# A change to a kernel

A Trainium2 kernel in raw Bass. Each change is traced through the code before it is run; then its result is given, and at the end why.

## The inputs

From the reference program:

~~~python
kernel_name = 'mk_adj_preln_d4_adj_r2_6e7de7'
~~~

The reference program's inputs, by name, type and shape:

~~~text
x: float32 [1354, 256]
adj: float32 [1354, 1354]
L0_gnn_t: float32 [1]
L0_gnn_weight: float32 [256, 256]
L1_gnn_W1: float32 [256, 64]
L1_gnn_W2: float32 [64, 64]
L1_gnn_W3: float32 [256, 64]
L1_gnn_U1: float32 [2, 256, 256]
L1_gnn_U2: float32 [2, 256, 256]
L1_gnn_U3: float32 [2, 256, 256]
L1_gnn_gamma: float32 [256]
L1_gnn_beta: float32 [256]
L2_gnn_Wq: float32 [256, 2048]
L2_gnn_Wk: float32 [256, 2048]
L2_gnn_Wv: float32 [256, 2048]
L2_gnn_Wout: float32 [2048, 256]
L3_gnn_W_sa: float32 [256, 256]
L3_gnn_a_sa: float32 [1, 512]
L3_gnn_W_gcnb: float32 [256, 256]
L3_gnn_b_gcnb: float32 [256]
L3_gnn_Wa: float32 [1, 512]
L3_gnn_ba: float32 [1]
L3_gnn_Wb: float32 [1, 512]
L3_gnn_bb: float32 [1]
~~~

## The kernel

This version passes the check below. Parts that the changes do not touch are left out, as marked.

~~~python
import numpy as np
import concourse.bass as bass
from concourse import mybir
from contextlib import ExitStack
N, D, HEADS, D_ATTN, STEPS = 1354, 256, 8, 64, 2
P = 128
T = -(-N // P)
KD = D // P
ROWS = [min(P, N - t * P) for t in range(T)]
BANK = 512
CHUNKS = [(c * BANK, min(BANK, N - c * BANK)) for c in range(-(-N // BANK))]
QUADS = [range(4 * b, min(4 * b + 4, T)) for b in range(len(CHUNKS))]
LN_EPS = 1e-5
P_NUC = 0.9
MASKED = -1e6
SPAN = float(np.log(N / (1 - P_NUC)) + 0.05)
SEARCH = 24
FAST = (9, 11)
HN = (N + HEADS - 2 + HEADS - 1) // HEADS
# ... lines 20 to 26 stand in the diff
def graph_layers(nc, x_in, adj, t_gate, W0, W1, W2, W3, U1, U2, U3, gamma, beta, Wq, Wk, Wv, Wout,
                 W_sa, a_sa, W_g, b_g, Wa, ba, Wb, bb, out):
    ctx = ExitStack()
    with ctx:
        def sb(name, cols):
            return ctx.enter_context(nc.sbuf_tensor(name, [P, cols], fp32))
        def sem(name):
            return ctx.enter_context(nc.semaphore(name))
        slot_a = sb("slot_a", T * N)
        slot_b = sb("slot_b", T * N)
        slot_x = sb("slot_x", T * D)
        slot_h = sb("slot_h", T * 257)
        slot_t = sb("slot_t", KD * N)
        slot_v = sb("slot_v", T * 260)
        slot_k = sb("slot_k", KD * PADDED)
        slot_p = sb("slot_p", 2 * T * P)
        slot_u = sb("slot_u", 12 * D)
        slot_w = sb("slot_w", 1024)
# ... lines 45 to 52 left out
        h = slot_h[:, 0:T * D].rearrange("p (t d) -> p t d", t=T)
        hT = slot_t[:, :].rearrange("p (k n) -> p k n", k=KD)
        v = slot_v[:, 0:T * D].rearrange("p (t d) -> p t d", t=T)
        pT = slot_p[:, :].rearrange("p (s k n) -> p s k n", s=2, k=T)
        rings = tmp[:, :].rearrange("p (r d) -> p r d", r=4)
        qwT = slot_k[0:D_ATTN, 0:N]
        kT1 = slot_k[0:D_ATTN, N:2 * N]
        q1T = slot_p[0:D_ATTN, 0:N]
        junk = slot_p[:, 0:N]
        junk_a = slot_p[:, N:2 * N]
        u1 = slot_u[:, 0:4 * D].rearrange("p (k s d) -> p k s d", k=KD, s=STEPS)
        u2 = slot_u[:, 4 * D:8 * D].rearrange("p (k s d) -> p k s d", k=KD, s=STEPS)
        u3 = slot_u[:, 8 * D:12 * D].rearrange("p (k s d) -> p k s d", k=KD, s=STEPS)
        w0 = slot_w[:, 0:2 * D].rearrange("p (k d) -> p k d", k=KD)
        w1 = slot_w[:, 512:640].rearrange("p (k d) -> p k d", k=KD)
        w3 = slot_w[:, 640:768].rearrange("p (k d) -> p k d", k=KD)
# ... lines 69 to 84 stand in the diff
        hs = slot_h[:, :].rearrange("p (t d) -> p t d", t=T)
        hg = slot_v[:, :].rearrange("p (t d) -> p t d", t=T)
        w_s = slot_u[:, N:N + 2 * 257].rearrange("p (k d) -> p k d", k=KD)
        w_c = slot_u[:, N + 514:N + 514 + 2 * 260].rearrange("p (k d) -> p k d", k=KD)
        left = slot_u[:, 0:N]
        z = slot_k[:, 0:2 * N].rearrange("p (s n) -> p s n", s=2)
        a_left = slot_w[:, 0:D]
        a_right = slot_w[:, D:2 * D]
        bg_b = slot_w[:, 2 * D:3 * D]
        dot_junk = slot_w[:, 3 * D:4 * D]
        w_rep = ab[:, 0:2 * P].rearrange("p (k d) -> p k d", k=KD)
        conv = slot_p[:, 0:T * D].rearrange("p (t d) -> p t d", t=T)
        at = [0]
        def table(cols):
            at[0] += cols
            return small[:, at[0] - cols:at[0]]
# ... lines 101 to 104 left out
        top, neg_top, total, goal, low, cand, mass, good = (table(T) for _ in range(8))
        kept, kept_inv, above, cut, quota, down_to = (table(T) for _ in range(6))
        top8, sum8 = (table(8 * T).rearrange("p (t s) -> p t s", t=T) for _ in range(2))
        ones_row, flags, flags_all = table(1), table(2), table(2)
        flags_int = table(2).bitcast(mybir.dt.int32)
        steps = table(SEARCH)
        step_now = table(1)
        ts, one_minus_ts = table(1), table(1)
        right, gate_a, gate_b, den = table(T), table(T), table(T), table(T)
        ba_b, bb_b, w_left = table(1), table(1), table(KD)
# ... lines 115 to 136 stand in the diff
        s_sup, s_sup_taken, s_mix0, s_x0 = (sem(n) for n in ("support", "support_taken", "layer0_product", "x0"))
        s_sums, s_inv, s_s_ready = (sem(n) for n in ("sums", "inv", "s_ready"))
        s_proj, s_proj_taken = sem("l1_proj"), sem("l1_proj_taken")
        s_logit, s_top, s_exp = sem("logits"), sem("top"), sem("exp")
        s_a_rows, s_kept_inv = sem("a_rows"), sem("kept_inv")
        s_a_tr, s_pt_act, s_pt_dve = sem("a_transposed"), sem("pT_act"), sem("pT_dve")
# ... lines 143 to 149 stand in the diff
        s_htr, s_hpt_act, s_hpt_dve = sem("head_tr"), sem("head_pT_act"), sem("head_pT_dve")
        s_hinv, s_pv, s_x_add = sem("head_inv"), sem("pv"), sem("x_added")
        s_unbias, s_l3w, s_l3proj, s_l3proj_taken = sem("unbiased"), sem("l3_w"), sem("l3_proj"), sem("l3_proj_taken")
        s_left, s_left_taken = sem("left"), sem("left_taken")
        s_z, s_e, s_edge = sem("z"), sem("edge_exp"), sem("edge")
        s_conv, s_conv_taken, s_gate = sem("conv"), sem("conv_taken"), sem("gate")
        s_gat, s_mixed, s_sig, s_done = sem("gat"), sem("mixed"), sem("sigmoid"), sem("done")
        s_dve, s_act_passed, s_pool = sem("dve_chain"), sem("act_passed"), sem("pool_chain")
        s_halve, s_cut, s_halve_on, s_cut_on, s_tied = (
            [sem(f"{n}_step{i}") for i in range(STEPS)] for n in ("halve", "cut", "halve_on", "cut_on", "tied"))
        s_flags, s_flags_all = sem("flags"), sem("flags_all")
        s_x_final, s_hg, s_dve_passed = sem("x_final"), sem("hg"), sem("dve_passed")
# ... lines 162 to 164 left out
        def col_tiles(w):
            return w.rearrange("(k p) d -> p k d", p=P)
        TL, RL = T - 1, ROWS[-1]
        DIFFUSED = 6 + 4 * T
# ... lines 169 to 176 left out
        def _(sp):
            sp.dma_start(x[:, 0:TL, :], rows_of(x_in, 0, TL)).then_inc(s_x_in, 16)
            sp.wait_ge(s_x_pad, 1)
            sp.dma_start(x[0:RL, TL, :], x_in[TL * P:N, :]).then_inc(s_x_in, 16)
            sp.dma_start(w0, col_tiles(W0)).then_inc(s_w_in, 16)
# ... lines 182 to 185 left out
            sp.dma_start(rows_b[0:RL, TL, :], adj[TL * P:N, :]).then_inc(s_adj_in[2], 16)
            sp.dma_start(ts, t_gate.partition_broadcast(P)).then_inc(s_w_in, 16)
            sp.dma_start(w1, col_tiles(W1)).then_inc(s_w_in, 16)
            sp.dma_start(w3, col_tiles(W3)).then_inc(s_w_in, 16)
            sp.dma_start(w2, W2).then_inc(s_w_in, 16)
            for u, src in ((u1, U1), (u2, U2), (u3, U3)):
                for s in range(STEPS):
                    sp.dma_start(u[:, :, s, :], col_tiles(src[s, :, :])).then_inc(s_u_in, 16)
# ... lines 194 to 196 left out
            sp.dma_start(rows_of(y_dram, 0, TL), x[:, 0:TL, :]).then_inc(s_x_out, 16)
            sp.dma_start(y_dram[TL * P:N, :], x[0:RL, TL, :]).then_inc(s_x_out, 16)
            sp.wait_ge(s_step, DIFFUSED)
            sp.dma_start(adjT[:, 0:TL, :], rows_of(adj, 0, TL)).then_inc(s_adj_again, 16)
            sp.dma_start(adjT[0:RL, TL, :], adj[TL * P:N, :]).then_inc(s_adj_again, 16)
            sp.wait_ge(s_x_out, 32)
            sp.wait_ge(s_step, DIFFUSED + T)
# ... lines 204 to 216 stand in the diff
            for j, (w, half) in enumerate(((Wa, 0), (Wb, 0), (Wa, 1), (Wb, 1))):
                src = w[0, half * D:(half + 1) * D].rearrange("(k p a) -> p k a", p=P, a=1)
                for kd in range(KD):
                    sp.dma_start(w_c[:, kd, D + j:D + j + 1], src[:, kd, :]).then_inc(s_l3_in, 16)
            sp.dma_start(a_left, a_sa[0, 0:D].partition_broadcast(P)).then_inc(s_l3_in, 16)
            sp.dma_start(a_right, a_sa[0, D:2 * D].partition_broadcast(P)).then_inc(s_l3_in, 16)
            sp.dma_start(bg_b, b_g.partition_broadcast(P)).then_inc(s_l3_in, 16)
            sp.dma_start(ba_b, ba.partition_broadcast(P)).then_inc(s_l3_in, 16)
            sp.dma_start(bb_b, bb.partition_broadcast(P)).then_inc(s_l3_in, 16)
            for t in range(T):
                sp.wait_ge(s_done, t + 1)
                sp.dma_start(out[t * P:t * P + ROWS[t], :], x[0:ROWS[t], t, :]).then_inc(s_out, 16)
            sp.wait_ge(s_out, 16 * T)
        @block.gpsimd
        def _(pool):
# ... lines 232 to 236 left out
            nc.gpsimd.memset(x[:, TL, :], 0.0).then_inc(s_x_pad, 1)
            link(nc.gpsimd.memset(ident[:, :], 0.0))
            nc.gpsimd.affine_select(out=ident[:, :], in_=ident[:, :], compare_op=ALU.not_equal, fill=1.0, base=0,
                                    pattern=[[-1, P]], channel_multiplier=1).then_inc(s_ident, 1)
# ... lines 241 to 246 left out
            def any_row(s):
                pool.wait_ge(s_flags, s + 1)
                nc.gpsimd.partition_all_reduce(flags_all, flags, P, bass.bass_isa.ReduceOp.max).then_inc(s_flags_all, 1)
            pool.wait_ge(s_x_out, 32)
            n = 0
            for stage in range(6):
                for t in range(T):
# ... lines 254 to 256 left out
                    nc.gpsimd.tensor_tensor(y[0:ROWS[t], t, :], (y if stage else h)[0:ROWS[t], t, :],
                                            rings[0:ROWS[t], n % 4, :], ALU.add).then_inc(s_y_add, 1)
# ... lines 259 to 261 left out
                if stage == 4:
                    pool.wait_ge(s_y_add, n)
                    pool.wait_ge(s_adj_again, 32)
                    for k in range(T):
                        r = ROWS[k]
                        for c, w in CHUNKS:
                            part = adjT[0:r, k, c:c + w]
# ... lines 269 to 272 left out
                    pool.sem_inc(s_bias, 1)
# ... lines 274 to 276 left out
            for t in range(T):
                nc.gpsimd.tensor_tensor(h[0:ROWS[t], t, :], h[0:ROWS[t], t, :], beta_b[0:ROWS[t], :],
                                        ALU.add).then_inc(s_y_add, 1)
            for t in range(T):
                r = ROWS[t]
                pool.wait_ge(s_sig, t + 1)
                nc.gpsimd.tensor_tensor(x[0:r, t, :], x[0:r, t, :], conv[0:r, t, :], ALU.add).then_inc(s_done, 1)
        @block.tensor
        def _(pe):
            def transpose_rows(q, src, ready, base):
                for b, quad in enumerate(QUADS):
                    pe.wait_ge(ready, base + quad[-1] + 1)
                    for kd in range(KD):
                        for i, t in enumerate(quad):
                            last = nc.tensor.transpose(bank(2 * b + kd)[:, i * P:i * P + ROWS[t]],
                                                       src[0:ROWS[t], t, kd * P:(kd + 1) * P],
# ... lines 293 to 300 stand in the diff
                                            start=(k == 0), stop=(k == T - 1))
                return last
            def times_hT(dst, w, t):
                for kd in range(KD):
                    last = nc.tensor.matmul(dst, hT[:, kd, t * P:t * P + ROWS[t]], w[:, kd, :],
                                            start=(kd == 0), stop=(kd == KD - 1))
                return last
# ... lines 308 to 311 left out
            for b, quad in enumerate(QUADS):
# ... lines 313 to 359 left out
            def step_done(last):
                last.then_inc(s_step, 1)
# ... lines 362 to 366 left out
            def attention_step(s, rhs):
                def product(t):
# ... lines 369 to 371 left out
                    dst = bank(step_bank(), D, ROWS[t])
# ... lines 373 to 376 left out
                for t in range(T):
                    pe.wait_ge(s_a_rows, T * s + t + 1)
                    for b, quad in enumerate(QUADS):
# ... lines 380 to 383 left out
                        last.then_inc(s_a_tr, 1)
# ... lines 385 to 390 left out
            for kd in range(KD):
                for c0, cw in CHUNKS:
                    dst = bank(step_bank(), cw)
                    for k in range(T):
                        last = nc.tensor.matmul(dst, h[0:ROWS[k], k, kd * P:(kd + 1) * P],
                                                adjT[0:ROWS[k], k, c0:c0 + cw], start=(k == 0), stop=(k == T - 1))
# ... lines 397 to 404 left out
                    step_done(times_adjT(bank(step_bank(), D, ROWS[t]), v, t))
            attention_step(0, h)
            transpose_rows(2, v, s_step_taken, DIFFUSED - 2 * T)
            wait_hT(2)
            for t in range(T):
                step_done(times_hT(bank(step_bank(), 2 * D, ROWS[t]), u3.rearrange("p k s d -> p k (s d)"), t))
            project_qk(1)
# ... lines 412 to 469 stand in the diff
                                last = nc.tensor.transpose(
                                    bank(3 + b)[0:ROWS[k], j * P:j * P + ROWS[i]],
                                    att[0:ROWS[i], i % 2, k * P:k * P + ROWS[k]], ident[0:ROWS[i], 0:ROWS[i]])
# ... lines 473 to 491 stand in the diff
            pe.wait_ge(s_x_add, 1 + HEADS * T)
            transpose_rows(4, h, s_h_rows, 3 * T)
            wait_hT(4)
            u = 0
            for b, quad in enumerate(QUADS):
                pe.wait_ge(s_unbias, quad[-1] + 1)
                for k in range(T):
                    if u >= 6:
                        pe.wait_ge(s_adjT_act if u % 2 == 0 else s_adjT_dve, (17 if u % 2 == 0 else 16) + (u - 6) // 2 + 1)
                    for i, t in enumerate(quad):
# ... lines 502 to 534 left out
        def _(act):
            def norm_rows(n):
# ... lines 537 to 541 left out
                for t in range(T):
                    nc.scalar.activation(h[:, t, :], x[:, t, :], ACT.Relu, bias=nmean[:, t:t + 1],
                                         scale=rstd[:, t:t + 1]).then_inc(s_h_rows, 1)
            def take_hT(q):
                for b, (c0, cw) in enumerate(CHUNKS):
                    act.wait_ge(s_tr, 6 * q + 2 * b + 2)
                    nc.scalar.activation(hT[:, 1, c0:c0 + cw], bank(2 * b + 1, cw), ACT.Copy).then_inc(s_hT_act, 1)
# ... lines 549 to 551 left out
            for b, (c0, cw) in enumerate(CHUNKS):
                for k in range(T):
                    if u % 2 == 0:
                        act.wait_ge(s_adj_tr, u + 1)
                        nc.scalar.activation(adjT[0:ROWS[k], k, c0:c0 + cw], bank(u % 8, cw, ROWS[k]),
                                             ACT.Copy).then_inc(s_adjT_act, 1)
                    u += 1
            for t in range(T):
                act.wait_ge(s_sup, t + 1)
                nc.scalar.activation(v[0:ROWS[t], t, :], bank(t % 8, D, ROWS[t]), ACT.Copy).then_inc(s_sup_taken, 1)
# ... lines 562 to 573 left out
            def take_qk(s):
                for first, dst in ((0, q1T), (3, kT1), (0, qwT)):
                    for c, (c0, cw) in enumerate(CHUNKS):
                        n = 9 * s + (0 if dst is q1T else 3 if dst is kT1 else 6) + c
                        act.wait_ge(s_proj, n + 1)
                        nc.scalar.activation(dst[:, c0:c0 + cw], bank(first + c, cw, D_ATTN),
                                             ACT.Copy).then_inc(s_proj_taken, 1)
# ... lines 581 to 588 left out
            parts = [0]
            def part(src, scale, r):
                if parts[0] >= 4:
                    act.wait_ge(s_y_add, parts[0] - 3)
                parts[0] += 1
                nc.scalar.activation(rings[0:r, (parts[0] - 1) % 4, :], src, ACT.Copy,
                                     scale=scale).then_inc(s_part, 1)
            def next_step():
                act.wait_ge(s_step, taken[0] + 1)
# ... lines 598 to 601 left out
            for kd in range(KD):
                for c0, cw in CHUNKS:
                    b = next_step()
                    nc.scalar.activation(hT[:, kd, c0:c0 + cw], bank(b, cw), ACT.Copy).then_inc(s_step_taken, 1)
            act.wait_ge(s_inv, 1)
            for inv in (row_inv, col_inv):
                for t in range(T):
# ... lines 609 to 611 left out
                    nc.scalar.activation(v[0:r, t, :], psum[0:r, b * BANK + D:b * BANK + 2 * D], ACT.Copy,
                                         scale=inv[0:r, t:t + 1]).then_inc(s_step_taken, 1)
# ... lines 614 to 617 left out
            def take_pT(s, t):
                i = T * s + t
                act.wait_ge(s_a_tr, 3 * i + 3)
# ... lines 621 to 626 left out
                nc.scalar.activation(pT[0:RL, t % 2, TL, 0:r], bank(b0 + 2)[0:RL, 2 * P:2 * P + r],
                                     ACT.Copy).then_inc(s_pt_act, 1)
            def attention(s):
                def product(t):
# ... lines 631 to 633 left out
                    if s == 0:
                        nc.scalar.activation(v[0:r, t, :], bank(b, D, r), ACT.Copy,
                                             scale=kept_inv[0:r, t:t + 1]).then_inc(s_step_taken, 1)
# ... lines 637 to 645 left out
            take_hT(2)
            for t in range(T):
                r = ROWS[t]
                b = next_step()
                part(bank(b, D, r), 1.0, r)
                nc.scalar.activation(v[0:r, t, :], psum[0:r, b * BANK + D:b * BANK + 2 * D],
                                     ACT.Copy).then_inc(s_step_taken, 1)
            take_qk(1)
            exps(1)
# ... lines 655 to 672 stand in the diff
                        act.wait_ge(s_neg, a * T + (t + 1))
                        nc.scalar.activation(att[0:r, t % 2, :], att[0:r, t % 2, :], ACT.Exp,
                                             bias=neg_top[0:r, t:t + 1],
                                             accum_out=total[0:r, t:t + 1]).then_inc(s_hexp, 1)
# ... lines 677 to 689 stand in the diff
            norm_rows(4)
            take_hT(4)
            u = 0
            for b, (c0, cw) in enumerate(CHUNKS):
                for k in range(T):
                    if u % 2 == 0:
                        act.wait_ge(s_adj_tr, 33 + u + 1)
                        nc.scalar.activation(adjT3[0:ROWS[k], k, c0:c0 + cw], bank(u % 6, cw, ROWS[k]),
                                             ACT.Copy).then_inc(s_adjT_act, 1)
                    u += 1
            for c, (c0, cw) in enumerate(CHUNKS):
                act.wait_ge(s_left, c + 1)
                nc.scalar.activation(left[:, c0:c0 + cw], bank(c, cw), ACT.Copy).then_inc(s_left_taken, 1)
            for t in range(T):
                act.wait_ge(s_l3proj, t + 1)
                r = ROWS[t]
                nc.scalar.activation(hg[0:r, t, :], bank((4, 6)[t % 2] + 1, 260, r), ACT.Copy).then_inc(s_hg, 1)
            for k in range(T):
                act.wait_ge(s_z, k + 1)
                nc.scalar.activation(edge[0:ROWS[k], k, :], z[0:ROWS[k], k % 2, :], ACT.Exp,
                                     scale=-1.0).then_inc(s_e, 1)
# ... lines 711 to 718 left out
        def _(dve):
# ... lines 720 to 724 left out
            def norm_stats(n, ready, count):
# ... lines 726 to 732 left out
                nc.vector.tensor_scalar(var_eps, mean_var[:, :, 1], LN_EPS, None, ALU.add).then_inc(s_ln_var, 1)
                dve.wait_ge(s_ln_std, n + 1)
                link(nc.vector.reciprocal(rstd, std))
                nc.vector.scalar_tensor_tensor(out=nmean, in0=mean_var[:, :, 0], scalar=-1.0, in1=rstd,
                                               op0=ALU.mult, op1=ALU.mult).then_inc(s_ln_coef, 1)
            def take_hT(q):
                for b, (c0, cw) in enumerate(CHUNKS):
                    dve.wait_ge(s_tr, 6 * q + 2 * b + 1)
                    nc.vector.tensor_copy(hT[:, 0, c0:c0 + cw], bank(2 * b, cw)).then_inc(s_hT_dve, 1)
# ... lines 742 to 744 left out
            for b, (c0, cw) in enumerate(CHUNKS):
                for k in range(T):
                    if u % 2:
                        dve.wait_ge(s_adj_tr, u + 1)
                        nc.vector.tensor_copy(adjT[0:ROWS[k], k, c0:c0 + cw],
                                              bank(u % 8, cw, ROWS[k])).then_inc(s_adjT_dve, 1)
# ... lines 751 to 759 left out
            for t in range(T):
                r = ROWS[t]
                dve.wait_ge(s_mix0, t + 1)
                nc.vector.scalar_tensor_tensor(out=x[0:r, t, :], in0=bank(t % 8, D, r), scalar=ts[0:r, :],
                                               in1=x[0:r, t, :], op0=ALU.mult, op1=ALU.add).then_inc(s_x0, 1)
# ... lines 765 to 771 left out
            for k in range(T):
                r = ROWS[k]
                dst = adjT[0:r, k, k * P:k * P + r]
# ... lines 775 to 777 left out
            def tops(s):
                for t in range(T):
# ... lines 780 to 783 left out
                    nc.vector.tensor_scalar(neg_top[0:r, t:t + 1], top[0:r, t:t + 1], -1.0, None,
                                            ALU.mult).then_inc(s_top, 1)
            def halve(s, first, count, done):
                with dve.Fori(0, count) as i:
                    base = i * (T + 5)
                    nc.vector.tensor_copy(step_now, steps[:, bass.ds(i + first, 1)]).then_inc(done, 1)
                    dve.wait_ge(done, base + 1)
                    nc.vector.scalar_tensor_tensor(out=cand, in0=low, scalar=step_now, in1=low,
                                                   op0=ALU.mult, op1=ALU.add).then_inc(done, 1)
                    dve.wait_ge(done, base + 2)
                    for t in range(T):
                        r = ROWS[t]
                        if t >= 2:
                            dve.wait_ge(done, base + (t + 1))
# ... lines 798 to 801 left out
                    dve.wait_ge(done, base + (T + 2))
# ... lines 803 to 807 left out
                    dve.wait_ge(done, base + (T + 5))
            def threshold(halvings, done):
# ... lines 810 to 816 left out
                for t in range(T):
                    r = ROWS[t]
                    part = (junk, junk_a)[t % 2]
# ... lines 820 to 880 left out
            def attention(s):
                def keep(t):
                    r = ROWS[t]
                    nc.vector.scalar_tensor_tensor(
                        out=rows_b[0:r, t, :], in0=rows_b[0:r, t, :], scalar=cut[0:r, t:t + 1], in1=rows_b[0:r, t, :],
                        op0=ALU.is_ge, op1=ALU.mult, accum_out=kept[0:r, t:t + 1]).then_inc(s_a_rows, 1)
# ... lines 887 to 889 left out
                for t in range(T):
# ... lines 891 to 895 left out
                    dve.wait_ge(s_a_tr, 3 * i + 2)
# ... lines 897 to 908 left out
            for t in range(T):
                last = nc.vector.tensor_scalar(x[:, t, :], x[:, t, :], rstd[:, t:t + 1], nmean[:, t:t + 1],
                                               ALU.mult, ALU.add)
            link(last)
            dve.wait_ge(s_gb_in, 32)
            for t in range(T):
                r = ROWS[t]
                last = nc.vector.tensor_tensor(x[0:r, t, :], x[0:r, t, :], gamma_b[0:r, :], ALU.mult)
            link(last)
            dve.wait_ge(s_y_add, 7 * T)
            for t in range(T):
# ... lines 920 to 936 stand in the diff
                        r = ROWS[i]
                        dve.wait_ge(s_hexp, a * T + (i + 1))
                        nc.vector.reciprocal(kept_inv[0:r, i:i + 1], total[0:r, i:i + 1]).then_inc(s_hinv, 1)
                        nc.vector.scalar_tensor_tensor(out=att[0:r, i % 2, :], in0=bias[0:r, i, :], scalar=MASKED / 2,
                                                       in1=att[0:r, i % 2, :], op0=ALU.is_gt,
                                                       op1=ALU.mult).then_inc(s_masked, 1)
                    if t < T:
                        r = ROWS[t]
                        own_wait(dve, s_qk, a * T + (t + 1), s_dve_passed)
                        nc.vector.tensor_tensor_reduce(out=att[0:r, t % 2, :], in0=psum[0:r, 0:N], in1=bias[0:r, t, :],
# ... lines 947 to 961 stand in the diff
                        dve.wait_ge(s_pv, a * T + (i + 1))
                        dve.wait_ge(s_hinv, a * T + (i + 1))
                        dve.wait_ge(s_x_add, a * T + (i + 1))
                        nc.vector.scalar_tensor_tensor(out=x[0:r, i, :], in0=bank(6 + i % 2, D, r),
# ... lines 966 to 971 stand in the diff
            norm_stats(4, s_x_add, 1 + HEADS * T)
            for t in range(T):
                nc.vector.scalar_tensor_tensor(out=bias[0:ROWS[t], t, :], in0=bias[0:ROWS[t], t, :], scalar=MASKED / 2,
                                               in1=bias[0:ROWS[t], t, :], op0=ALU.is_gt,
                                               op1=ALU.mult).then_inc(s_unbias, 1)
            take_hT(4)
            dve.wait_ge(s_l3_in, L3_LOADS)
            for kd in range(KD):
                for a_row, dst in ((a_left, w_left[:, kd:kd + 1]), (a_right, w_s[:, kd, D:D + 1])):
                    link(nc.vector.scalar_tensor_tensor(out=dot_junk, in0=w_s[:, kd, 0:D], scalar=1.0, in1=a_row,
                                                        op0=ALU.mult, op1=ALU.mult, accum_out=dst))
            for kd in range(KD):
                last = nc.vector.tensor_scalar(w_rep[:, kd, :], ident[:, :], 0.0, w_left[:, kd:kd + 1],
                                               ALU.mult, ALU.add)
            last.then_inc(s_l3w, 1)
            u = 0
            for b, (c0, cw) in enumerate(CHUNKS):
                for k in range(T):
                    if u % 2:
                        dve.wait_ge(s_adj_tr, 33 + u + 1)
                        nc.vector.tensor_copy(adjT3[0:ROWS[k], k, c0:c0 + cw],
                                              bank(u % 6, cw, ROWS[k])).then_inc(s_adjT_dve, 1)
# ... lines 994 to 1005 left out
            def mask_edge(k):
                r = ROWS[k]
                dve.wait_ge(s_e, k + 1)
                nc.vector.scalar_tensor_tensor(out=edge[0:r, k, :], in0=adjT3[0:r, k, :], scalar=0.0,
                                               in1=edge[0:r, k, :], op0=ALU.not_equal, op1=ALU.mult).then_inc(s_edge, 1)
            for k in range(T):
# ... lines 1012 to 1016 left out
                nc.vector.scalar_tensor_tensor(out=z[0:r, k % 2, :], in0=left[0:r, :], scalar=right[0:r, k:k + 1],
                                               in1=z[0:r, k % 2, :], op0=ALU.add, op1=ALU.max).then_inc(s_z, 1)
# ... lines 1019 to 1035 left out
            for t in range(T):
# ... lines 1037 to 1042 left out
                nc.vector.scalar_tensor_tensor(out=conv[0:r, t, :], in0=bank(2 + t % 2, D, r),
                                               scalar=den[0:r, t:t + 1], in1=conv[0:r, t, :],
                                               op0=ALU.mult, op1=ALU.add).then_inc(s_mixed, 1)
# ... lines 1046 to 1064 left out
~~~

## The check

Each version is built for the chip and then run in the instruction-level simulator with its race detector on. The run must end, and the outputs must be finite and agree with the reference within bounds. A version can fail by a data race, a semaphore race, a deadlock, NaN or inf, wrong values, a read of memory that it has not written, or a refusal by the build. The simulator fills memory that was never written with NaN and refuses most reads of bytes that still belong to an earlier tile.

## Change 1, to the kernel above

~~~diff
--- before.py
+++ after.py
@@ -20,7 +20,13 @@
 LEAD = 8
 PADDED = LEAD + HN * HEADS + 8
 CGROUPS = [range(0, 3), range(3, 6), range(6, 8)]
+HI, LO = 0, 1
+PASSES = ((HI, HI), (HI, LO), (LO, HI))
+W_SCALE = 64.0
+LOG_P_SCALE = float(np.log(1024.0))
+STAGE = HEADS * D
 fp32 = mybir.dt.float32
+fp16 = mybir.dt.float16
 ALU = mybir.AluOpType
 ACT = mybir.ActivationFunctionType
 AX_X = mybir.AxisListType.X
@@ -69,16 +75,21 @@
         w2 = slot_w[0:D_ATTN, 768:832]
         gamma_b = ab[:, 0:D]
         beta_b = ab[:, D:2 * D]
-        C2 = HEADS * D
-        wq = slot_b[:, 0:2 * C2].rearrange("p (k n) -> p k n", k=KD)
-        wk = slot_b[:, 2 * C2:4 * C2].rearrange("p (k n) -> p k n", k=KD)
-        wv = slot_b[:, 4 * C2:6 * C2].rearrange("p (k n) -> p k n", k=KD)
-        wout = slot_w[:, 0:2 * D].rearrange("p (k d) -> p k d", k=KD)
+        def parts(slot, cols, pattern, **sizes):
+            return slot[:, 0:cols].bitcast(fp16).rearrange(pattern, s=2, **sizes)
+        def weight(m):
+            return parts(slot_b[:, 2 * STAGE * m:2 * STAGE * (m + 1)], 2 * STAGE, "p (s k n) -> p s k n", k=KD)
+        wv, wk, wq = (weight(m) for m in range(3))
+        stage_in = (slot_u[:, 0:STAGE], slot_b[:, 6 * STAGE:7 * STAGE])
+        wout_in = slot_w[:, 0:2 * D].rearrange("p (k d) -> p k d", k=KD)
+        wout = parts(slot_w[:, 2 * D:4 * D], 2 * D, "p (s k d) -> p s k d", k=KD)
         bias = adjT
-        qT = slot_v[:, 0:KD * PADDED].rearrange("p (k n) -> p k n", k=KD)
+        hT2 = parts(slot_t, KD * N, "p (s k n) -> p s k n", k=KD)
+        qT = parts(slot_v, KD * PADDED, "p (s k n) -> p s k n", k=KD)
         vT = qT
-        kT = slot_k[:, :].rearrange("p (k n) -> p k n", k=KD)
-        vw = h
+        kT = parts(slot_k, KD * PADDED, "p (s k n) -> p s k n", k=KD)
+        vw = parts(slot_h, T * D, "p (s t d) -> p s t d", t=T)
+        pT2 = [parts(slot_p[:, i * T * P:(i + 1) * T * P], T * P, "p (s k n) -> p s k n", k=T) for i in range(2)]
         att = slot_u[:, 0:2 * N].rearrange("p (s n) -> p s n", s=2)
         edge = adjT
         adjT3 = rows_b
@@ -115,22 +126,29 @@
         psum = ctx.enter_context(nc.psum_tensor("psum", [P, 8 * BANK], fp32))
         def bank(b, w=BANK, rows=P):
             return psum[0:rows, b * BANK:b * BANK + w]
+        PT_PIECES = ((P, 0, 4), (P, 4, 8), (P, 8, T - 1), (ROWS[-1], T - 1, T))
+        UNSCALE = (1 / W_SCALE, 1 / W_SCALE, D ** -0.5 / W_SCALE)
+        def pt_bank(k0, k1, rows, r):
+            return bank(3 + k0 // 4)[0:rows, (k0 % 4) * P:(k0 % 4 + k1 - k0) * P].rearrange(
+                "p (k n) -> p k n", n=P)[:, :, 0:r]
         def own_wait(engine, signal, value, passed):
             engine.wait_ge(signal, value)
             engine.sem_inc(passed, 1)
         def head_bank(half, g, group):
             return psum[:, (3 * half + g) * BANK:(3 * half + g) * BANK + len(group) * HN].rearrange(
                 "p (c i) -> p c i", i=HN)
-        def head_cols(dst, half, b, group):
+        def head_cols(dst, part, half, b, group):
             start = b * -2 + (LEAD + group[0])
-            run = dst[:, half, bass.ds(start, HN * HEADS)].rearrange("p (i c) -> p c i", c=HEADS)
+            run = dst[:, part, half, bass.ds(start, HN * HEADS)].rearrange("p (i c) -> p c i", c=HEADS)
             return run[:, 0:len(group), :]
         y_dram = nc.dram_tensor("x_after_layer_0", (N, D), fp32, kind="Internal").ap()
         s_x_pad, s_x_in, s_w_in, s_ident, s_ones = (sem(n) for n in ("x_pad", "x_in", "w_in", "ident", "ones"))
         s_adj_in = [sem(f"adj_in{b}") for b in range(3)]
         s_u_in, s_gb_in, s_x_out, s_x_back, s_adj_again = (
             sem(n) for n in ("u_in", "gamma_beta_in", "x_spilled", "x_back", "adj_again"))
-        s_wqkv, s_wout, s_l3_in, s_out = (sem(n) for n in ("wqkv_in", "wout_in", "layer3_in", "out"))
+        s_stage = [sem("stage_in0"), sem("stage_in1")]
+        s_w_hi, s_w_lo, s_wout_hi, s_wout_lo = (sem(n) for n in ("w_hi", "w_lo", "wout_hi", "wout_lo"))
+        s_wout, s_l3_in, s_out = (sem(n) for n in ("wout_in", "layer3_in", "out"))
         s_ln_var, s_ln_std, s_ln_coef, s_h_rows = (sem(n) for n in ("ln_var", "ln_std", "ln_coef", "h_rows"))
         s_tr, s_hT_dve, s_hT_act = (sem(n) for n in ("transposed", "hT_dve", "hT_act"))
         s_adj_tr, s_adjT_dve, s_adjT_act = (sem(n) for n in ("adj_tr", "adjT_dve", "adjT_act"))
@@ -143,7 +161,7 @@
         s_step, s_step_taken = sem("l1_step"), sem("l1_step_taken")
         s_part, s_y_add = sem("y_part"), sem("y_added")
         s_bias = sem("bias")
-        s_hproj, s_hproj_dve, s_hproj_act = sem("head_proj"), sem("head_proj_dve"), sem("head_proj_act")
+        s_hproj, s_hproj_dve, s_hproj_act = sem("head_proj"), sem("head_proj_lo"), sem("head_proj_hi")
         s_vw, s_vw_act, s_vw_dve = sem("vw"), sem("vw_act"), sem("vw_dve")
         s_qk, s_biased, s_neg, s_hexp, s_masked = (
             sem(n) for n in ("qk", "biased", "neg_max", "head_exp", "masked"))
@@ -204,13 +222,18 @@
             sp.wait_ge(s_y_add, T)
             sp.dma_start(h[:, 0:TL, :], rows_of(y_dram, 0, TL)).then_inc(s_x_back, 16)
             sp.dma_start(h[0:RL, TL, :], y_dram[TL * P:N, :]).then_inc(s_x_back, 16)
-            sp.wait_ge(s_a_tr, 2 * 3 * T)
-            sp.dma_start(wv, col_tiles(Wv)).then_inc(s_wqkv, 16)
-            sp.dma_start(wk, col_tiles(Wk)).then_inc(s_wqkv, 16)
-            sp.dma_start(wq, col_tiles(Wq)).then_inc(s_wqkv, 16)
+            for u in range(6):
+                if u == 0:
+                    sp.wait_ge(s_step, DIFFUSED)
+                elif u == 1:
+                    sp.wait_ge(s_a_tr, 2 * 3 * T)
+                else:
+                    sp.wait_ge(s_w_lo, u - 1)
+                w = (Wv, Wk, Wq)[u // KD]
+                sp.dma_start(stage_in[u % 2], w[(u % KD) * P:(u % KD + 1) * P, :]).then_inc(s_stage[u % 2], 16)
             with sp.Fori(0, HEADS) as a:
-                sp.wait_ge(s_vw, a * T + 1)
-                sp.dma_start(wout, Wout[bass.ds(a * D, D), :].rearrange("(k p) d -> p k d", p=P)).then_inc(s_wout, 16)
+                sp.wait_ge(s_wout_lo, a + 1)
+                sp.dma_start(wout_in, Wout[bass.ds(a * D, D), :].rearrange("(k p) d -> p k d", p=P)).then_inc(s_wout, 16)
             sp.wait_ge(s_x_add, 1 + HEADS * T)
             sp.dma_start(w_s[:, :, 0:D], col_tiles(W_sa)).then_inc(s_l3_in, 16)
             sp.dma_start(w_c[:, :, 0:D], col_tiles(W_g)).then_inc(s_l3_in, 16)
@@ -293,8 +316,8 @@
                                                        ident[0:ROWS[t], 0:ROWS[t]])
                         last.then_inc(s_tr, 1)
             def wait_hT(q):
-                pe.wait_ge(s_hT_dve, 3 * (q + 1))
-                pe.wait_ge(s_hT_act, 3 * (q + 1))
+                pe.wait_ge(s_hT_dve, 3 * (q + 1) + (3 if q > 3 else 0))
+                pe.wait_ge(s_hT_act, 3 * (q + 1) + (3 if q > 3 else 0))
             def times_adjT(dst, rhs, t, lhs=adjT):
                 for k in range(T):
                     last = nc.tensor.matmul(dst, lhs[0:ROWS[k], k, t * P:t * P + ROWS[t]], rhs[0:ROWS[k], k, :],
@@ -412,58 +435,55 @@
             logits(1)
             attention_step(1, v)
             transpose_rows(3, h, s_h_rows, 2 * T)
-            wait_hT(3)
-            pe.wait_ge(s_wqkv, 16 * 3)
+            pe.wait_ge(s_hT_dve, 15)
             pe.wait_ge(s_bias, 1)
+            def split_product(dst, pieces, last_of=None):
+                for n, (lhs, rhs) in enumerate(pieces):
+                    for m, (pl, pr) in enumerate(PASSES):
+                        last = nc.tensor.matmul(dst, lhs(pl), rhs(pr), start=(n == 0 and m == 0),
+                                                stop=(n == len(pieces) - 1 and m == len(PASSES) - 1))
+                return last
             def head(a, base):
                 def project(which, w):
+                    pe.wait_ge(s_w_lo, KD * (which + 1))
                     for half in range(KD):
                         for g, group in enumerate(CGROUPS):
                             if which:
-                                pe.wait_ge(s_hproj_act if half else s_hproj_dve, a * 9 + (3 * (which - 1) + g + 1))
+                                pe.wait_ge(s_hproj_dve, a * 18 + (6 * (which - 1) + 3 * half + g + 1))
                             for i, c in enumerate(group):
-                                for kd in range(KD):
-                                    last = nc.tensor.matmul(
-                                        bank(3 * half + g)[:, i * HN:(i + 1) * HN],
-                                        w[:, kd, c * D + half * P:c * D + (half + 1) * P],
-                                        hT[:, kd, bass.ds(base, HN)], start=(kd == 0), stop=(kd == KD - 1))
+                                c0 = c * D + half * P
+                                last = split_product(
+                                    bank(3 * half + g)[:, i * HN:(i + 1) * HN],
+                                    [(lambda p, kd=kd: w[:, p, kd, c0:c0 + P],
+                                      lambda p, kd=kd: hT2[:, p, kd, bass.ds(base, HN)]) for kd in range(KD)])
                             last.then_inc(s_hproj, 1)
                 project(0, wv)
                 project(1, wk)
-                pe.wait_ge(s_hproj_dve, a * 9 + 3)
-                pe.wait_ge(s_hproj_act, a * 9 + 3)
-                pe.wait_ge(s_wout, a * 16 + 16)
+                pe.wait_ge(s_hproj_dve, a * 18 + 6)
+                pe.wait_ge(s_wout_lo, a + 2)
                 pe.wait_ge(s_x_add, a * T + 1)
                 for t in range(T):
                     if t >= 2:
-                        if t % 2:
-                            pe.wait_ge(s_vw_dve, a * 5 + (t - 1) // 2)
-                        else:
-                            pe.wait_ge(s_vw_act, a * 6 + t // 2)
-                    for kd in range(KD):
-                        last = nc.tensor.matmul(bank(6 + t % 2, D, ROWS[t]),
-                                                vT[:, kd, LEAD + t * P:LEAD + t * P + ROWS[t]], wout[:, kd, :],
-                                                start=(kd == 0), stop=(kd == KD - 1))
-                    last.then_inc(s_vw, 1)
+                        pe.wait_ge(s_vw_dve, a * T + (t - 1))
+                    split_product(bank(6 + t % 2, D, ROWS[t]),
+                                  [(lambda p, kd=kd: vT[:, p, kd, LEAD + t * P:LEAD + t * P + ROWS[t]],
+                                    lambda p, kd=kd: wout[:, p, kd, :]) for kd in range(KD)]).then_inc(s_vw, 1)
                 project(2, wq)
-                pe.wait_ge(s_hproj_dve, a * 9 + 9)
-                pe.wait_ge(s_hproj_act, a * 9 + 9)
+                pe.wait_ge(s_hproj_dve, a * 18 + 18)
                 for t in range(T + 2):
                     if t < T:
                         if t:
                             pe.wait_ge(s_biased, a * T + t)
                         for c, (c0, cw) in enumerate(CHUNKS):
-                            for kd in range(KD):
-                                last = nc.tensor.matmul(bank(c, cw, ROWS[t]),
-                                                        qT[:, kd, LEAD + t * P:LEAD + t * P + ROWS[t]],
-                                                        kT[:, kd, LEAD + c0:LEAD + c0 + cw],
-                                                        start=(kd == 0), stop=(kd == KD - 1))
+                            last = split_product(
+                                bank(c, cw, ROWS[t]),
+                                [(lambda p, kd=kd: qT[:, p, kd, LEAD + t * P:LEAD + t * P + ROWS[t]],
+                                  lambda p, kd=kd: kT[:, p, kd, LEAD + c0:LEAD + c0 + cw]) for kd in range(KD)])
                         last.then_inc(s_qk, 1)
                     if 1 <= t <= T:
                         i = t - 1
                         pe.wait_ge(s_masked, a * T + (i + 1))
                         if i:
-                            pe.wait_ge(s_hpt_act, a * T + i)
                             pe.wait_ge(s_hpt_dve, a * T + i)
                         for b, quad in enumerate(QUADS):
                             for j, k in enumerate(quad):
@@ -473,19 +493,14 @@
                             last.then_inc(s_htr, 1)
                     if t >= 2:
                         i = t - 2
-                        pe.wait_ge(s_hpt_act, a * T + (i + 1))
                         pe.wait_ge(s_hpt_dve, a * T + (i + 1))
                         if i == 0:
-                            pe.wait_ge(s_vw_act, a * 6 + 6)
-                            pe.wait_ge(s_vw_dve, a * 5 + 5)
+                            pe.wait_ge(s_vw_dve, a * T + T)
                         if i >= 2:
                             pe.wait_ge(s_x_add, a * T + i)
-                        for k in range(T):
-                            last = nc.tensor.matmul(bank(6 + i % 2, D, ROWS[i]),
-                                                    pT[0:ROWS[k], i % 2, k, 0:ROWS[i]], vw[0:ROWS[k], k, :],
-                                                    start=(k == 0), stop=(k == T - 1))
-                        last.then_inc(s_pv, 1)
-            pe.sem_inc(s_vw, 1)
+                        split_product(bank(6 + i % 2, D, ROWS[i]),
+                                      [(lambda p, k=k: pT2[i % 2][0:ROWS[k], p, k, 0:ROWS[i]],
+                                        lambda p, k=k: vw[0:ROWS[k], p, k, :]) for k in range(T)]).then_inc(s_pv, 1)
             with pe.Fori(0, 2) as g:
                 with pe.Fori(0, 4) as b:
                     head(g * 4 + b, g * 677 + b * 169)
@@ -655,18 +670,29 @@
             attention(1)
             norm_rows(2)
             norm_rows(3)
-            take_hT(3)
+            for b, (c0, cw) in enumerate(CHUNKS):
+                for kd in range(KD):
+                    act.wait_ge(s_tr, 6 * 3 + 2 * b + kd + 1)
+                    nc.scalar.activation(hT2[:, HI, kd, c0:c0 + cw], bank(2 * b + kd, cw),
+                                         ACT.Copy).then_inc(s_hT_act, 1)
+            for u in range(6):
+                act.wait_ge(s_stage[u % 2], 16 * (u // 2 + 1))
+                nc.scalar.activation((wv, wk, wq)[u // KD][:, HI, u % KD, :], stage_in[u % 2], ACT.Copy,
+                                     scale=W_SCALE).then_inc(s_w_hi, 1)
             def head(a, b):
+                act.wait_ge(s_wout, a * 16 + 16)
+                nc.scalar.activation(wout[:, HI, :, :], wout_in, ACT.Copy, scale=W_SCALE).then_inc(s_wout_hi, 1)
                 for which, dst in enumerate((vT, kT, qT)):
-                    for g, group in enumerate(CGROUPS):
-                        own_wait(act, s_hproj, a * 18 + (6 * which + 3 + g + 1), s_act_passed)
-                        nc.scalar.activation(head_cols(dst, 1, b, group), head_bank(1, g, group), ACT.Copy,
-                                             scale=1.0 / 16 if which == 2 else 1.0).then_inc(s_hproj_act, 1)
+                    for half in range(KD):
+                        for g, group in enumerate(CGROUPS):
+                            own_wait(act, s_hproj, a * 18 + (6 * which + 3 * half + g + 1), s_act_passed)
+                            nc.scalar.activation(head_cols(dst, HI, half, b, group), head_bank(half, g, group),
+                                                 ACT.Copy, scale=UNSCALE[which]).then_inc(s_hproj_act, 1)
                     if which == 1:
-                        for t in range(0, T, 2):
-                            act.wait_ge(s_vw, a * T + (t + 2))
-                            nc.scalar.activation(vw[0:ROWS[t], t, :], bank(6, D, ROWS[t]),
-                                                 ACT.Copy).then_inc(s_vw_act, 1)
+                        for t in range(T):
+                            act.wait_ge(s_vw, a * T + (t + 1))
+                            nc.scalar.activation(vw[0:ROWS[t], HI, t, :], bank(6 + t % 2, D, ROWS[t]),
+                                                 ACT.Copy, scale=1 / W_SCALE).then_inc(s_vw_act, 1)
                 for t in range(T + 1):
                     if t < T:
                         r = ROWS[t]
@@ -677,13 +703,11 @@
                     if t:
                         i = t - 1
                         r = ROWS[i]
-                        act.wait_ge(s_htr, a * (3 * T) + (3 * i + 3))
-                        nc.scalar.activation(pT[:, i % 2, 0:4, 0:r],
-                                             bank(3).rearrange("p (k n) -> p k n", n=P)[:, :, 0:r], ACT.Copy)
-                        nc.scalar.activation(pT[:, i % 2, 8:10, 0:r],
-                                             bank(5, 2 * P).rearrange("p (k n) -> p k n", n=P)[:, :, 0:r], ACT.Copy)
-                        nc.scalar.activation(pT[0:RL, i % 2, TL, 0:r], bank(5)[0:RL, 2 * P:2 * P + r],
-                                             ACT.Copy).then_inc(s_hpt_act, 1)
+                        for b_, (rows, k0, k1) in enumerate(PT_PIECES):
+                            if b_ < 3:
+                                act.wait_ge(s_htr, a * (3 * T) + (3 * i + b_ + 1))
+                            nc.scalar.activation(pT2[i % 2][0:rows, HI, k0:k1, 0:r], pt_bank(k0, k1, rows, r),
+                                                 ACT.Copy).then_inc(s_hpt_act, 1)
             with act.Fori(0, 2) as g:
                 with act.Fori(0, 4) as b:
                     head(g * 4 + b, b)
@@ -920,17 +944,36 @@
                 r = ROWS[t]
                 nc.vector.tensor_tensor(x[0:r, t, :], x[0:r, t, :], h[0:r, t, :], ALU.add).then_inc(s_x_final, 1)
             norm_stats(3, s_x_final, T)
-            take_hT(3)
+            for b, (c0, cw) in enumerate(CHUNKS):
+                for kd in range(KD):
+                    dve.wait_ge(s_hT_act, 9 + 2 * b + kd + 1)
+                    nc.vector.tensor_tensor(hT2[:, LO, kd, c0:c0 + cw], bank(2 * b + kd, cw),
+                                            hT2[:, HI, kd, c0:c0 + cw], ALU.subtract).then_inc(s_hT_dve, 1)
+            for u in range(6):
+                w = (wv, wk, wq)[u // KD]
+                dve.wait_ge(s_w_hi, u + 1)
+                nc.vector.scalar_tensor_tensor(out=w[:, LO, u % KD, :], in0=stage_in[u % 2], scalar=W_SCALE,
+                                               in1=w[:, HI, u % KD, :], op0=ALU.mult,
+                                               op1=ALU.subtract).then_inc(s_w_lo, 1)
             def head(a, b):
+                dve.wait_ge(s_wout_hi, a + 1)
+                nc.vector.scalar_tensor_tensor(out=wout[:, LO, :, :], in0=wout_in, scalar=W_SCALE,
+                                               in1=wout[:, HI, :, :], op0=ALU.mult,
+                                               op1=ALU.subtract).then_inc(s_wout_lo, 1)
                 for which, dst in enumerate((vT, kT, qT)):
-                    for g, group in enumerate(CGROUPS):
-                        dve.wait_ge(s_hproj, a * 18 + (6 * which + g + 1))
-                        nc.vector.tensor_scalar(head_cols(dst, 0, b, group), head_bank(0, g, group),
-                                                1.0 / 16 if which == 2 else 1.0, None, ALU.mult).then_inc(s_hproj_dve, 1)
+                    for half in range(KD):
+                        for g, group in enumerate(CGROUPS):
+                            dve.wait_ge(s_hproj_act, a * 18 + (6 * which + 3 * half + g + 1))
+                            nc.vector.scalar_tensor_tensor(
+                                out=head_cols(dst, LO, half, b, group), in0=head_bank(half, g, group),
+                                scalar=UNSCALE[which], in1=head_cols(dst, HI, half, b, group),
+                                op0=ALU.mult, op1=ALU.subtract).then_inc(s_hproj_dve, 1)
                     if which == 1:
-                        for t in range(1, T, 2):
-                            dve.wait_ge(s_vw, a * T + (t + 2))
-                            nc.vector.tensor_copy(vw[0:ROWS[t], t, :], bank(7, D, ROWS[t])).then_inc(s_vw_dve, 1)
+                        for t in range(T):
+                            dve.wait_ge(s_vw_act, a * T + (t + 1))
+                            nc.vector.scalar_tensor_tensor(
+                                out=vw[0:ROWS[t], LO, t, :], in0=bank(6 + t % 2, D, ROWS[t]), scalar=1 / W_SCALE,
+                                in1=vw[0:ROWS[t], HI, t, :], op0=ALU.mult, op1=ALU.subtract).then_inc(s_vw_dve, 1)
                 for t in range(T + 2):
                     if 1 <= t <= T:
                         i = t - 1
@@ -947,15 +990,17 @@
                                                        scale=1.0, scalar=-3.0e38, op0=ALU.add, op1=ALU.max,
                                                        accum_out=top[0:r, t:t + 1]).then_inc(s_biased, 1)
                         dve.wait_ge(s_biased, a * T + (t + 1))
-                        nc.vector.tensor_scalar(neg_top[0:r, t:t + 1], top[0:r, t:t + 1], -1.0, None,
-                                                ALU.mult).then_inc(s_neg, 1)
+                        nc.vector.tensor_scalar(neg_top[0:r, t:t + 1], top[0:r, t:t + 1], -1.0, LOG_P_SCALE,
+                                                ALU.mult, ALU.add).then_inc(s_neg, 1)
                     if 1 <= t <= T:
                         i = t - 1
                         r = ROWS[i]
-                        dve.wait_ge(s_htr, a * (3 * T) + (3 * i + 2))
-                        nc.vector.tensor_copy(pT[:, i % 2, 4:8, 0:r],
-                                              bank(4).rearrange("p (k n) -> p k n", n=P)[:, :, 0:r]
-                                              ).then_inc(s_hpt_dve, 1)
+                        for b_, (rows, k0, k1) in enumerate(PT_PIECES):
+                            dve.wait_ge(s_hpt_act, a * (4 * T) + (4 * i + b_ + 1))
+                            last = nc.vector.tensor_tensor(
+                                pT2[i % 2][0:rows, LO, k0:k1, 0:r], pt_bank(k0, k1, rows, r),
+                                pT2[i % 2][0:rows, HI, k0:k1, 0:r], ALU.subtract)
+                        last.then_inc(s_hpt_dve, 1)
                     if t >= 2:
                         i = t - 2
                         r = ROWS[i]
@@ -966,6 +1011,7 @@
                                                        scalar=kept_inv[0:r, i:i + 1], in1=x[0:r, i, :],
                                                        op0=ALU.mult, op1=ALU.add).then_inc(s_x_add, 1)
             dve.sem_inc(s_x_add, 1)
+            dve.sem_inc(s_wout_lo, 1)
             with dve.Fori(0, 2) as g:
                 with dve.Fori(0, 4) as b:
                     head(g * 4 + b, b)
~~~

### Trace

1. Hunks in order.
- Constants: PASSES, W_SCALE=64, LOG_P_SCALE=ln 1024, STAGE=2048, fp16.
- Views: fp16 hi/lo views over slot_b (wv, wk, wq), slot_t (hT2), slot_v (qT/vT), slot_k (kT), slot_h (vw), slot_p (pT2), slot_w (wout). Staging sits in slot_u and slot_b.
- Helpers and semaphores: PT_PIECES, UNSCALE, pt_bank, head_cols with a part; s_stage, s_w_hi/lo, s_wout_hi/lo.
- SP: six staged weight loads, and wout_in gated by s_wout_lo.
- PE: wait_hT offset, three-pass products in banks 0-7, waits mostly on DVE counters; `pe.sem_inc(s_vw, 1)` removed.
- ACT: writes every HI part. DVE: writes every LO part, and neg_top gains LOG_P_SCALE.

2. Do the views fit? T=11, N=1354, RL=74, HN=170, PADDED=1376. `weight(m)` takes 4096 fp32 columns, or 8192 fp16 = 2·2·2048. Three end at 12288, and stage 1 takes 12288:14336 of slot_b's 14894. Stage 0 is slot_u 0:2048, over u1 and u2 but not u3 (2048:3072). slot_v needs 2752 of 2860, slot_h 2816 of 2827, and each pT2 half 1408 of slot_p's 2816. wout is slot_w 512:1024. All fit.

3. Is staging overwritten early? u=0 waits `s_step, DIFFUSED` = 50, after the diffusion products. u=1 waits `s_a_tr` 66, after the last rows_b transpose. u=2..5 wait `s_w_lo` 1..4, so the LO reader of the same half has finished (u=2 needs item 0, u=5 needs item 3). ACT waits 16, 32, 48 on each stage semaphore, with one load in flight on each. ACT's first HI write into slot_b follows attention(1) in ACT program order, whose take_pT waits reach `3*i+3` = 66 at i=21. Closed.

4. hT2 counts. Three earlier calls leave 9 on each counter. The q=3 loop adds 6, giving 15, which matches `pe.wait_ge(s_hT_dve, 15)`. q=4 adds 3, and the wait is 3·5+3=18. DVE waits for `9 + 2*b + kd + 1` before reading the same bank, while ACT moves on to a different bank. All six banks are distinct. Closed.

5. wout cycle. `dve.sem_inc(s_wout_lo, 1)` makes the first SP wait (1) pass. Head 0: load gives s_wout 16, HI gives s_wout_hi 1, LO gives s_wout_lo 2, and PE waits a+2=2. Head 1: SP waits 2, so both readers of wout_in are done. Head 7: SP waits 8 and PE waits 9. ACT's HI rewrite for head a+1 follows its waits on head a's transposes, which PE issued after the vw products; MATMULs complete in program order by the Trainium skill's tensor engine page. No cycle and no overwrite.

6. Projections. Each head makes 18 increments of s_hproj, of ACT and of DVE. At which=1, half=0, g=0 the PE waits a·18+1, the first LO reader of bank 0. At which=2, half=1, g=2 it waits a·18+12. Each group takes at most 510 columns. ACT moves to the next bank while DVE reads the one it finished, so these reads are separated. head_cols starts at 2..14 and ends at most at 1374 of 1376; at b=3 it covers 2:1362, reaching the last column read, 1361. hT2's last base is 677+507=1184, ending at 1354.

7. vw. s_vw grows by 11 per head, and with the extra increment gone the waits are a·11+t+1. At t=2 the PE waits s_vw_dve a·11+1, so bank 6 is free; at t=10 it waits a·11+9. The first pv waits for all 11. For the next head, s_x_add a·11+1 frees banks 6 and 7. Is qT over vT safe? The qT projections are issued after every vw product, so yes.

8. Operands and numbers. Matmuls use fp16 on both sides into fp32 PSUM. Every new DVE instruction reads at most one PSUM tensor and writes fp16 only to SBUF, so the PSUM write-dtype rule is untouched. The 64 is removed by 1/64, and the q factor is 1/16/64. The factor 1024 in exp enters both total and pT, so kept_inv cancels it. P values reach at most 1024, inside fp16. The dropped LO·LO term is small. No NaN source appears.

9. pT pieces. `PT_PIECES` gives k 0:4, 4:8, 8:10 and 10:11. `bank(3 + k0 // 4)` gives banks 3, 4, 5 and 5: piece 2 reads bank 5 columns 0:256, piece 3 reads bank 5 columns 256:384 on rows 0:74. ACT waits htr 3i+1, 3i+2, 3i+3, and none for piece 3. The PE waits s_hpt_dve a·11+i before refilling, and the last DVE piece follows all ACT pieces, so data and counts hold: 44 per head for ACT, 11 for DVE.

10. What separates ACT and DVE within bank 5? After ACT piece 2 raises s_hpt_act to 44a+4i+3, `dve.wait_ge(s_hpt_act, a * (4 * T) + (4 * i + b_ + 1))` with b_=2 lets DVE read bank 5. ACT issues piece 3 on bank 5 directly after its own piece 2, with no wait on DVE. Nothing orders ACT piece 3 against DVE piece 2, both touching partitions 0:74, quadrants 0 to 2. The Trainium skill's PSUM page says two engines on one bank × quadrant collide, reads against reads included, even on disjoint columns. The removed code gave bank 4 to DVE and both parts of bank 5 to ACT, so it had no such pair.

11. Does timing always part them? With the skill's cycle formulas at r=128, ACT needs about 570, 570, 357 and 250 ns, ending near 1750. DVE piece 0 starts near 570 and takes about 658 ns, as does piece 1, so piece 2 starts near 1890. The usual schedule may therefore keep them apart, but only by DVE being busy. An order-based detector sees the pair as unordered; one that needs a write, or a real overlap, does not.

12. Deadlock in the head loop? DVE does mask(i), logits t, neg t, then pT LO(i). ACT does exp(t), which needs neg t, then pT HI(i). PE feeds qk(t) before transpose(t-1). At t=T only the masks and pT remain. No cycle.

13. Weighing. Buffers, counts and scales close. The one fault is the unordered ACT/DVE pair on bank 5 at the first head, i=0; it depends on schedule and on read pairs counting as a bank conflict. The forecast is a bank conflict, held with moderate confidence.

Verdict before the run: it fails with a data race (chance of passing: 48 in 100).

### Result

The version failed with a data race.

~~~text
PsumBankConflict: PSUM bank conflict (core 0): DVE READ(psum) and the earlier Activation READ(psum) both use PSUM bank 5, partitions 0-31, and nothing orders them: the earlier instruction is Activation instruction #366 and engine DVE is only synchronized with Activation instructions through #365.
Prior Instruction I-4764 : ACT Activation out=[dt.float16@slot_p_set+1280:[[5632, 74], [1, 128]]] in=[dt.float32@psum_set+2816:[[4096, 74], [1, 128]], 0, 1, 0] func=ActivationFunctionType.Copy  update:S[head_pT_act]++1
Current Instruction I-6751 : DVE TensorTensor wait:S[head_pT_act]>=R[DVE_tmp_6748] out=[dt.float16@slot_p_set+2432:[[5632, 128], [1, 256]]] in=[dt.float32@psum_set+2560:[[4096, 128], [1, 256]], dt.float16@slot_p_set+1024:[[5632, 128], [1, 256]]] op=AluOpType.subtract 
~~~

## Trying a fix

Step 10 found it: Activation #366 reads `psum_set+2816` (piece 3) and DVE reads `psum_set+2560` (piece 2), both bank 5, while DVE is synchronized only through #365. DVE must await both ACT pieces of the bank; the next refill already waits for DVE.

~~~diff
--- before.py
+++ after.py
@@ -997,5 +997,5 @@
                         r = ROWS[i]
                         for b_, (rows, k0, k1) in enumerate(PT_PIECES):
-                            dve.wait_ge(s_hpt_act, a * (4 * T) + (4 * i + b_ + 1))
+                            dve.wait_ge(s_hpt_act, a * (4 * T) + (4 * i + (1, 2, 4, 4)[b_]))
                             last = nc.vector.tensor_tensor(
                                 pT2[i % 2][0:rows, LO, k0:k1, 0:r], pt_bank(k0, k1, rows, r),
~~~

DVE piece 2 now waits for 4i+4, so ACT has finished both reads of bank 5; pieces 0 and 1 keep their waits on banks 3 and 4. ACT issues all four pieces without waiting for DVE, so no cycle arises, and the 44 increments per head stay. The projections and `vw` use a different bank at each ACT step. What remains is a hidden fault later in the heads or a value outside the bounds. Chance of passing: 84 in 100.

The patched version passed the check.

The run confirms that waiting for 4i+4 orders both bank 5 pieces, and the check reported no second fault; the patched version was not run on a chip. The patch cures the fault. The same wait at `b_` = 3 adds no order, since `b_` = 2 already supplies it. It gives up the overlap of DVE's third piece with ACT's fourth.

## Why change 1 failed

The Trainium skill's PSUM page gives the deciding rule: two engines on one bank and quadrant must be kept apart, reads and disjoint columns included. Before the change, each bank of the transposes had one reading engine, so the copies needed no wait between ACT and DVE. On a chip, where the reads overlap, the page measures error 1004 and mostly wrong reader data; whether this kernel's timing overlaps them was not run.

The trace in hindsight. The forecast was right, by the right cause; step 10 decided it.

Step 12 is false in one clause: "At t=T only the masks and pT remain". At t=11 DVE also runs the `t >= 2` block, adding i=9 into x, and at t=12 it adds i=10. Its list of DVE work omits that block throughout.

Step 11's open doubt, whether a read pair that timing might part would be reported, is settled: the checker asks only for an order. Its times are formula estimates, not run. Steps 3 and 4 rest partly on left-out lines, such as the diffusion products and DVE's earlier `take_hT` calls; the head-loop code behind steps 5, 7 and 12 is mostly printed. The patched version's pass supports the counts and scales closed in steps 2 to 9.

To carry over. When a change lets two engines read the same PSUM bank piece by piece, check that every two accesses by different engines to the same bank and quadrant are ordered one way or the other, not just the pair that shares data; reads and disjoint columns count.
